# A change to a kernel

A Trainium2 kernel in raw Bass. Each change is traced through the code before it is run; then its result is given, and at the end why.

## The inputs

The reference program's inputs, by name, type and shape:

~~~text
x: float32 [2, 1024, 256]
ctx_1024: float32 [2, 77, 256]
mask_BxSxS2_ik1: int32 [2, 1024, 77]
L0_attn_Wq: float32 [256, 256]
L0_attn_Wk: float32 [256, 256]
L0_attn_Wv: float32 [256, 256]
L0_attn_rel_table: float32 [511, 16]
L0_attn_gamma: float32 [256]
L0_attn_beta: float32 [256]
L0_xattn_Wq: float32 [16, 256, 16]
L0_xattn_Wk: float32 [16, 256, 16]
L0_xattn_Wv: float32 [16, 256, 16]
L0_xattn_Wu: float32 [256, 256]
L0_xattn_bu: float32 [256]
L0_ffn_W1: float32 [8, 256, 1024]
L0_ffn_b1: float32 [8, 1024]
L0_ffn_W2: float32 [8, 1024, 256]
L0_ffn_b2: float32 [8, 256]
L0_ffn_gate_W: float32 [256, 8]
L0_ffn_shared_W: float32 [256, 256]
L0_ffn_shared_b: float32 [256]
L0_ffn_gamma: float32 [256]
L0_ffn_beta: float32 [256]
~~~

## The kernel

This version passes the check below. Parts that the changes do not touch are left out, as marked.

~~~python
from contextlib import ExitStack
import numpy as np
import concourse.bass as bass
from concourse import mybir
F32 = mybir.dt.float32
BF16 = mybir.dt.bfloat16
I32 = mybir.dt.int32
U32 = mybir.dt.uint32
ALU = mybir.AluOpType
ACT = mybir.ActivationFunctionType
AX = mybir.AxisListType
P = 128
# ... lines 13 to 16 left out
KC = D // P
# ... lines 18 to 45 left out
def decoder_layer(nc, x, ctx_in, mask, wq, wk, wv, rel_rows, attn_g, attn_b, xwq, xwk, xwv, xwu, xbu,
# ... lines 47 to 52 left out
    with scope:
# ... lines 54 to 72 left out
        before = sb("before", [P, P], BF16)
# ... lines 74 to 84 left out
        size_prod = sb("size_prod", [P, KC])[:, :]
# ... lines 86 to 97 left out
        head_rows = sb("head_rows", [P, 8])[:, :]
# ... lines 99 to 204 left out
        ps = scope.enter_context(nc.psum_tensor("ps", [P, 8, 512], F32))
# ... lines 206 to 220 left out
        bound_in, bound_ps, flag_set = sem("bound_in"), sem("bound_ps"), sem("flag_set")
# ... lines 222 to 251 left out
        proj = ([(kind, m, n) for m in range(KC) for kind in "qk" for n in range(4)]
                + [("v", b, n) for b in range(B) for n in range(4)])
        qk_at = [c for c, (kind, _, _) in enumerate(proj) if kind != "v"]
        v_at = [c for c, (kind, _, _) in enumerate(proj) if kind == "v"]
# ... lines 256 to 266 left out
        def needed(on, eng, which):
            eng.wait_ge(flag_set, which + 1)
            flag = on.alloc_register(f"flag_{which}_{on.engine.name}")
            on.reg_load(flag, flags[0:1, which:which + 1])
            return eng.If_ne(flag, 0)
        @block.sync
        def _(sp):
# ... lines 274 to 278 left out
            sp.dma_start(head_rows, consts["head_rows"]).then_inc(w_in, 16)
# ... lines 280 to 311 left out
            for q, c in enumerate(qk_at):
                kind, m, n = proj[c]
# ... lines 314 to 316 left out
                first = len(qk_at) // 2 + 1
                if q == first:
                    for i in range(4):
                        sp.wait_ge(parts_out[i], 16 * (len(qk_at) // 8))
# ... lines 321 to 324 left out
            def all_parts_out():
                for i in range(4):
                    sp.wait_ge(parts_out[i], 16 * (len(qk_at) // 4))
# ... lines 328 to 443 left out
        def _(pool):
# ... lines 445 to 460 left out
            pool.wait_ge(v_ready, len(v_at))
# ... lines 462 to 469 left out
                        if g >= 1:
                            pool.wait_ge(bias_ps, g)
                        if g >= 2:
                            nc.gpsimd.tensor_copy(t_grp[:, :], table[:, 512 + 64 * HG * g:512 + 64 * HG * g + TG])
                        for c in range(B):
                            last = nc.gpsimd.tensor_copy(v_bias[:, :, :, c, :], values_of(c, g))
                        last.then_inc(vb_ready, 1)
                    if n == 0:
                        for i in range(2):
                            pool.wait_ge(stk_in[i], 16 * NSTK)
                        nc.gpsimd.memset(k2_pad, 0.0).then_inc(work_zero, 1)
            def shift_batch(b, row):
                rows = x_sb[:, CP * b:CP * (b + 1), :]
                return nc.gpsimd.tensor_tensor(rows, rows, row.unsqueeze(1).to_broadcast([P, CP, D]), ALU.add)
            for b in range(B):
                pool.wait_ge(*((xh_ready, NT + CP), (second_ready, CP))[b])
                shift_batch(b, xbu_sb).then_inc(x_shifted, 1)
            pool.wait_ge(xs_zero, 16 * 9)
            def load_w2(e):
                pool.dma_start(w2_sb[:, e], w2[e].rearrange("(k p) n -> p k n", p=P)).then_inc(w2_in, 16)
            for ch in range(NT // CHUNK):
                if ch == NT // CHUNK - 1:
                    pool.wait_ge(x2_added, NT // 2)
                    load_w2(0)
                pool.wait_ge(slot_ready, ch + 1)
                for t in range(CHUNK * ch, CHUNK * (ch + 1)):
                    for k in range(2):
                        nc.gpsimd.indirect_dma_start(
                            out=xs_dram, out_offset=bass.IndirectOffsetOnAxis(ap=slot[:, k, t:t + 1], axis=0),
                            in_=xh[:, t, :], in_offset=None).then_inc(scattered, 16)
                pool.wait_ge(sg_read, 2 * (ch + 1))
                rows = acc[:, CHUNK * ch:CHUNK * (ch + 1), :]
                nc.gpsimd.tensor_tensor(rows, rows, shared_b_sb.unsqueeze(1).to_broadcast([P, CHUNK, D]), ALU.add)\
                    .then_inc(sh_added, 1)
                if ch == NT // CHUNK - 1:
                    for e in range(1, EXPERTS):
                        pool.wait_ge(w2_in, 16 * e)
                        load_w2(e)
            pool.wait_ge(sg_act, NT // 4)
            nc.gpsimd.tensor_scalar(acc, acc, 0.5, None, ALU.mult).then_inc(halved, 1)
            nc.gpsimd.tensor_tensor(x_sb[:, :, :], x_sb[:, :, :], ffn_b_sb.unsqueeze(1).to_broadcast([P, NT, D]),
                                    ALU.add).then_inc(x_shifted, 1)
            pool.wait_ge(moved_ready, 1)
            for i in range(2):
                pool.wait_ge(y_stored[i], 16 * ((SLOT_TILES + 1 - i) // 2))
            for n, (first, end) in enumerate(ROUNDS):
                for t in range(first, end):
                    for k in range(2):
                        nc.gpsimd.indirect_dma_start(
                            out=y_in[:, t, k, :], out_offset=None, in_=ys_dram,
                            in_offset=bass.IndirectOffsetOnAxis(ap=slot_y[:, k, t:t + 1], axis=0)).then_inc(y_landed[n], 16)
        @block.scalar
        def _(act):
            n_sqrt = [0]
            def sqrt_of_var(first, end):
                n_sqrt[0] += 1
                act.wait_ge(ln_var, n_sqrt[0])
                r = rstd[:, first:end]
                nc.scalar.activation(r, r, ACT.Sqrt).then_inc(ln_std, 1)
            def natural(b):
                act.wait_ge(xt_ready[b], CP // 2)
                for k in range(KC):
                    for o in range(2):
                        src = xt_tile[:, k, S * b + 64 * (1 - o):S * b + 64 * (1 - o) + 1]
                        dst = xt_nat[:, k, S * b + o:S * b + o + 1]
                        nc.scalar.copy(dims(dst, [2, CP], [16, 64]), dims(src, [P, CP], [1, 64])).then_inc(nat_ready, 1)
            sqrt_of_var(0, CP)
            for pair in range(CP // 2):
                act.wait_ge(xt_ps, pair + 1)
                nc.scalar.copy(xt_tile[:, :, 2 * P * pair:2 * P * (pair + 1)],
                               ps[:, 6 + pair % 2, :].rearrange("p (k n) -> p k n", k=KC)).then_inc(xt_ready[0], 1)
            sqrt_of_var(CP, NT)
            for b in range(B):
                natural(b)
            def first_part(q):
                act.wait_ge(proj_ps, qk_at[q] + 1)
                if q >= 4:
                    act.wait_ge(parts_out[q % 4], 16 * (q // 4))
                nc.scalar.copy(parts[:, q % 4, 0, :], ps[:, qk_at[q] % PB, :]).then_inc(part0, 1)
            def second_part(q):
# ... lines 550 to 555 stand in the diff
                                   ps[:, c % PB, :].rearrange("p (t f) -> p t f", t=2)).then_inc(v_ready, 1)
                else:
                    q = qk_at.index(c)
# ... lines 559 to 565 stand in the diff
                    for h in range(HG):
                        u = HG * st + h
                        if h == 0:
                            act.wait_ge(p_free, NKT * g + (st + 1))
                        act.wait_ge(s_ready, NKT * HG * g + (u + 1))
                        nc.scalar.activation(probs[:, st % 2, h, :],
                                             ps[:, 2 * (u % 2):2 * (u % 2) + 2, :].rearrange("p a n -> p (a n)"),
                                             ACT.Exp, scale=float(D) ** -0.5).then_inc(s_free, 1)
            def turned_outputs(ch):
                for k in range(KC):
                    act.wait_ge(o2_ps, KC * ch + k + 1)
                    nc.scalar.copy(o2_t[:, k, :], ps[:, 6 + k, :]).then_inc(o2t_ready, 1)
            def turned_rows3(ch):
                for p in range(2):
                    act.wait_ge(x3_ps, 2 * ch + p + 1)
                    nc.scalar.copy(x3_t[:, :, 256 * p:256 * (p + 1)],
                                   ps[:, 6 + p, :].rearrange("p (k n) -> p k n", k=KC)).then_inc(x3_ready, 1)
            def shared_results(ch):
                if ch == 0:
                    act.wait_ge(xs_zero, 16 * 9)
                for p in range(2):
                    act.wait_ge(sg_ps, 2 * ch + p + 1)
                    t = CHUNK * ch + 2 * p
                    nc.scalar.copy(acc[:, t:t + 2, :], ps[:, 7 - p, :].rearrange("p (t f) -> p t f", t=2)).then_inc(sg_read, 1)
            for ch in range(NT // CHUNK):
                b, i = divmod(ch, 2)
                if i == 0:
                    with needed(nc.scalar, act, 1 + b):
                        act.wait_ge(shift2_out[b], 48)
                for hg in range(NG):
                    for pr in range(2):
                        u = 8 * ch + 2 * hg + pr
                        act.wait_ge(s2_ready, u + 1)
                        if pr == 0 and NG * ch + hg >= 2:
                            act.wait_ge(pv2_done, NG * ch + hg - 1)
                        nc.scalar.activation(probs2[:, hg % 2, 2 * pr:2 * pr + 2, :], ps[0:CTX + 1, 2 * (u % 2):2 * (u % 2) + 2, :],
                                             ACT.Exp, scale=float(DH) ** -0.5).then_inc(s2_free, 1)
                        if ch == 0 and (hg, pr) == (3, 0):
                            act.wait_ge(second_shift, 1)
                            for t in range(CP, NT):
                                nc.scalar.activation(xh[:, t, :], x_sb[:, t, :], ACT.Identity, scale=rstd[:, t:t + 1],
                                                     bias=shift[:, t:t + 1]).then_inc(second_ready, 1)
                        if ch >= 1 and (hg, pr) == (0, 1):
                            turned_outputs(ch - 1)
                        if ch >= 1 and (hg, pr) == (3, 0):
                            turned_rows3(ch - 1)
                if ch >= 1:
                    shared_results(ch - 1)
                if b == 0:
                    for p in range(2):
                        act.wait_ge(x2_ps, NG + 2 * i + p + 1)
                        nc.scalar.copy(x2_t[:, :, 256 * p:256 * (p + 1)],
                                       ps[:, 6 + p, :].rearrange("p (k n) -> p k n", k=KC)).then_inc(x2_ready, 1)
                    for m in range(KC):
                        act.wait_ge(q2_ps, NG + KC * i + m + 1)
                        nc.scalar.copy(q2_t[1][:, m, 512 * i:512 * (i + 1)], ps[:, 6 + m, :]).then_inc(q2_ready, 1)
            turned_outputs(3)
            turned_rows3(3)
            shared_results(3)
            act.wait_ge(both_ready, NT // CHUNK)
            nc.scalar.activation(over[:, :], over[:, :], ACT.Exp).then_inc(pair_ready, 1)
            for q in range(NT // 4):
                act.wait_ge(sh_added, q + 1)
                nc.scalar.activation(acc[:, 4 * q:4 * q + 4, :], acc[:, 4 * q:4 * q + 4, :], ACT.Gelu).then_inc(sg_act, 1)
            def turned_rows(j, buf, n):
                act.wait_ge(xs_ps, n)
                nc.scalar.copy(xs_t[:, buf, :, :], ps[:, 7, 0:KC * P].rearrange("p (k n) -> p k n", k=KC)).then_inc(xs_ready, 1)
            def activate(n):
                act.wait_ge(h_sum, n)
                nc.scalar.activation(hid, hid, ACT.Gelu).then_inc(h_act, 1)
            turned_rows(0, 0, 1)
            turned_rows(1, 1, 2)
            activate(1)
            turned_rows(2, 0, 3)
            activate(2)
            def round_act(i):
                for o in range(2):
                    turned_rows(2 * i + (o + 3), 1 - o, 2 * i + (o + 4))
                    activate(2 * i + (o + 3))
            with act.Fori(0, SURE) as i:
# ... lines 646 to 667 left out
        def _(dve):
# ... lines 669 to 710 left out
            def first_rest(q):
                dve.wait_ge(part0, q + 1)
                nc.vector.tensor_tensor(rest[:, q % 4, :], ps[:, qk_at[q] % PB, :], parts[:, q % 4, 0, :],
# ... lines 714 to 718 left out
            def largest(q):
                kind, m, n = proj[qk_at[q]]
                nc.vector.tensor_reduce(sizes[:, m, "qk".index(kind), n:n + 1], parts[:, q % 4, 0, :], AX.X, ALU.max, apply_absolute_value=True)
            for q in range(len(qk_at)):
# ... lines 723 to 726 left out
            third_part(len(qk_at) - 1)
            def bound(scale, which, linked):
                nc.vector.tensor_tensor(size_prod, size[:, :, 0], size[:, :, 1], ALU.mult).then_inc(bound_in, 1)
                dve.wait_ge(bound_ps, which + 1)
                linked(nc.vector.tensor_copy(head_bound, ps[0:1, 7, 0:H]))
                linked(nc.vector.tensor_reduce(most[:, 0:1], head_bound, AX.X, ALU.max))
                nc.vector.tensor_scalar(flags[:, which:which + 1], most[:, 0:1], BOUND / scale, None, ALU.is_gt)\
                    .then_inc(flag_set, 1)
            dve.wait_ge(part2, len(qk_at))
# ... lines 736 to 750 left out
            with needed(nc.vector, dve, 0):
# ... lines 752 to 762 left out
                for i in range(4):
                    dve.wait_ge(parts_out[i], 16 * (len(qk_at) // 4))
# ... lines 765 to 796 left out
            for m in range(KC):
                for j in range(H // KC):
                    last = nc.vector.tensor_scalar(k2_pad[:, :, H // KC * m + j, 0:CTX],
                                                   ps[:, 6, B * CTX * m:B * CTX * (m + 1)].rearrange("p (b t) -> p b t", b=B),
                                                   head_rows[:, j:j + 1], None, ALU.mult)
# ... lines 802 to 1050 left out
            nc.vector.scalar_tensor_tensor(out=tile_row[:, :], in0=ended_n, scalar=float(REGION_TILES), in1=rowf,
                                           op0=ALU.mult, op1=ALU.add).then_inc(route_done, 1)
            link(nc.vector.scalar_tensor_tensor(out=delta, in0=base, scalar=float(P), in1=region, op0=ALU.mult, op1=ALU.subtract))
            link(nc.vector.tensor_tensor(moved, picks[:, :, :, :].rearrange("p k t e -> p (k t) e"),
                                         delta.unsqueeze(1).to_broadcast([P, 2 * NT, EXPERTS]), ALU.mult))
            link(nc.vector.tensor_reduce(move, moved, AX.X, ALU.add))
            nc.vector.tensor_tensor(slot_y[:, :, :].rearrange("p k t -> p (k t)"), move,
                                    place_f[:, :, :].rearrange("p k t -> p (k t)"), ALU.add).then_inc(moved_ready, 1)
            dve.wait_ge(pair_ready, 1)
            link(nc.vector.tensor_scalar(over_one[:, :], over[:, :], 1.0, None, ALU.add))
            link(nc.vector.reciprocal(weight[:, 0, :], over_one[:, :]))
            link(nc.vector.tensor_tensor(weight[:, 1, :], over[:, :], weight[:, 0, :], ALU.mult))
            dve.sem_inc(weights_set, 1)
            def sum_hidden(buf, n, nb):
                dve.wait_ge(h_ps, n)
                dve.wait_ge(b1_landed[buf], nb)
                nc.vector.tensor_tensor(hid, ps[:, 0:2, :].rearrange("p a n -> p (a n)"), b1_row[:, buf, :],
                                        ALU.add).then_inc(h_sum, 1)
            def turned_hidden(n):
                dve.wait_ge(ht_ps, n)
                nc.vector.tensor_copy(hid_t, ps[:, 4:6, :].rearrange("p a (k n) -> p (a k) n", n=P)).then_inc(ht_ready, 1)
            def result(buf, n, landed, stored=None):
                dve.wait_ge(y_ps, n)
                dve.wait_ge(b2_landed[buf], landed)
                if stored is not None:
                    dve.wait_ge(y_stored[buf], stored)
                nc.vector.tensor_tensor(y_sb[:, buf, :], ps[:, 6, 0:D], b2_row[:, buf, :], ALU.add).then_inc(y_ready, 1)
            sum_hidden(0, 1, 16)
            turned_hidden(1)
            sum_hidden(1, 2, 16)
            result(0, 1, 16)
            def round_dve(i, first=False):
                for o in range(2):
                    turned_hidden(2 * i + (o + 2))
                    sum_hidden(o, 2 * i + (o + 3), 16 * i + 32)
                    result(1 - o, 2 * i + (o + 2), 16 * i + 16 * (o + 1), None if first and o == 0 else 16 * i + 16 * o)
            round_dve(0, True)
            with dve.Fori(1, SURE) as i:
                round_dve(i)
            for i in range(SURE, PAIRS):
                may_run(nc.vector, dve, i, round_dve, lambda i: (
                    (h_sum, 2 * i + 2, 2), (ht_ready, 2 * i + 1, 2), (y_ready, 2 * i + 1, 2)))
            turned_hidden(SLOT_TILES - 1)
            sum_hidden(0, SLOT_TILES, 16 * (PAIRS + 2))
            result(1, SLOT_TILES - 1, 16 * (PAIRS + 1), 16 * PAIRS)
            turned_hidden(SLOT_TILES)
            result(0, SLOT_TILES, 16 * (PAIRS + 2), 16 * (PAIRS + 1))
            dve.wait_ge(halved, 1)
            dve.wait_ge(x_shifted, 2 + B)
            def finish(n):
                rows = slice(*ROUNDS[n])
                dve.wait_ge(out_normed, n + 1)
                tiles = ROUNDS[n][1] - ROUNDS[n][0]
                link(nc.vector.tensor_tensor(acc[:, rows, :], acc[:, rows, :], ffn_g_sb.unsqueeze(1).to_broadcast([P, tiles, D]), ALU.mult))
                nc.vector.tensor_tensor(x_sb[:, rows, :], x_sb[:, rows, :], acc[:, rows, :], ALU.add).then_inc(out_ready, 1)
            for n, (first, end) in enumerate(ROUNDS):
                tiles = range(first, end)
                dve.wait_ge(y_landed[n], 32 * (end - first))
                rows = slice(first, end)
                for t in tiles:
                    last = nc.vector.scalar_tensor_tensor(out=acc[:, t, :], in0=y_in[:, t, 1, :], scalar=weight[:, 1, t:t + 1],
                                                          in1=acc[:, t, :], op0=ALU.mult, op1=ALU.add)
                link(last)
                dve.wait_ge(y_weighted, n + 1)
                link(nc.vector.tensor_tensor(acc[:, rows, :], acc[:, rows, :], y_in[:, rows, 0, :], ALU.add))
                for t in tiles:
                    last = nc.vector.bn_stats(stats[:, t, :], acc[:, t, :])
                link(last)
                for t in tiles:
                    last = nc.vector.bn_aggr(mv[:, t, :], stats[:, t, :])
                link(last)
                r = rstd[:, first:end]
                nc.vector.tensor_scalar(r, mv[:, first:end, 1], 1e-5, None, ALU.add).then_inc(ln_var, 1)
                dve.wait_ge(ln_std, B + n + 1)
                link(nc.vector.reciprocal(r, r))
                nc.vector.scalar_tensor_tensor(out=shift[:, rows], in0=mv[:, rows, 0], scalar=-1.0, in1=r, op0=ALU.mult, op1=ALU.mult)\
                    .then_inc(out_moments, 1)
                if n >= 1:
                    finish(n - 1)
            finish(len(ROUNDS) - 1)
# ... lines 1131 to 1136 stand in the diff
                    b, n = divmod(pair - 2, CP // 2)
                    pe.wait_ge(xt_ready[b], n + 1)
                for k in range(KC):
                    for j in range(2):
                        last = nc.tensor.transpose(ps[:, 6 + pair % 2, 256 * k + P * j:256 * k + P * (j + 1)],
                                                   xh[:, 2 * pair + j, P * k:P * (k + 1)], ident[:, :])
                last.then_inc(xt_ps, 1)
            def project(c):
                kind, m, n = proj[c]
                if c >= PB:
                    if proj[c - PB][0] == "v":
                        pe.wait_ge(v_ready, v_at.index(c - PB) + 1)
                    else:
                        pe.wait_ge(rest1, qk_at.index(c - PB) + 1)
                if c == 0:
                    pe.wait_ge(xt_ready[0], CP // 2)
                if c == 2:
                    pe.wait_ge(xt_ready[1], CP // 2)
                if c == proj.index(("k", 0, 0)):
                    pe.wait_ge(nat_ready, 4 * B)
                bank = ps[:, c % PB, :]
                if kind == "v":
                    for j in range(2):
                        t = S * m + P * (2 * n + j)
                        for k in range(KC):
                            last = nc.tensor.matmul(bank[:, D * j:D * (j + 1)], xt_nat[:, k, t:t + P], wv_sb[:, k, :],
                                                    start=(k == 0), stop=(k == KC - 1))
                else:
                    w, src = (wq_sb, xt_tile) if kind == "q" else (wk_sb, xt_nat)
                    for k in range(KC):
                        last = nc.tensor.matmul(bank, w[:, k, P * m:P * (m + 1)], src[:, k, 512 * n:512 * (n + 1)],
                                                start=(k == 0), stop=(k == KC - 1))
                last.then_inc(proj_ps, 1)
            for pair in range(CP // 2):
                turn_pair(pair)
            for c in range(2):
                project(c)
# ... lines 1174 to 1193 stand in the diff
                        pe.wait_ge(max_in[b], 16 * (NSTK - 1) * g + 16 * (NSTK - 1))
                        for h in range(HG):
                            for t in range(CP):
                                u = CP * (HG * b + h) + t
                                pe.wait_ge(max_read, B * HG * CP * g + (u + 1))
                                for half in range(2):
                                    last = nc.tensor.matmul(ps[:, 2 * (u % 2) + half, :], q_stk[b][0:96, h, P * t:P * (t + 1)],
                                                            k_stk[b][0:96, h, 512 * half:512 * (half + 1)], start=True, stop=True)
                                last.then_inc(max_ps, 1)
                pe.wait_ge(max_read, B * HG * CP * NG + 2)
                turn_maxima(row_max, NT, max_tr)
            def context(part):
                if part == 0:
                    pe.wait_ge(late_in, 16 * LATE_DMAS)
                    pe.wait_ge(table_in, 16 * 8)
                    for b in range(B):
                        for k in range(KC):
                            at = (CTX + 1) * (KC * b + k)
                            last = nc.tensor.transpose(ps[:, 6, at:at + CTX], ctx_sb[:, b, P * k:P * (k + 1)], ident[0:CTX, 0:CTX])
                    last.then_inc(ctx_ps, 1)
                elif part == 1:
                    pe.wait_ge(ctx_ready, 1)
                    for m in range(KC):
                        for k in range(KC):
                            last = nc.tensor.matmul(ps[:, 6, B * CTX * m:B * CTX * (m + 1)], xwk_sb[:, k, P * m:P * (m + 1)],
                                                    ctx_t[:, :, k, 0:CTX], start=(k == 0), stop=(k == KC - 1))
                    last.then_inc(kv2_ps, 1)
                elif part == 2:
                    pe.wait_ge(kv2_ready, 1)
                    for b in range(B):
                        for k in range(KC):
                            last = nc.tensor.matmul(ps[0:CTX + 1, 6, D * b:D * (b + 1)], ctx_t[:, b, k, :], xwv_sb[:, k, :],
                                                    start=(k == 0), stop=(k == KC - 1))
                    last.then_inc(kv2_ps, 1)
                elif part == 3:
                    pe.wait_ge(kv2_ready, 2)
                    pe.wait_ge(hide_ready, 1)
                if part in (3, 4):
                    if part == 4:
                        pe.wait_ge(hide_out, 1)
                    bank = ps[0:CTX + 1, 6, :].bitcast(BF16)
                    for t in range(CP):
                        last = nc.tensor.transpose(bank[:, P * t:P * (t + 1)], hide[:, CP * (part - 3) + t, :], ident_bf[:, :])
                    last.then_inc(hide_ps, 1)
            def turn_group(n, half):
                if half == 0:
                    pe.wait_ge(o_out, n + 1)
                for c in range(4):
                    last = nc.tensor.transpose(ps[:, 6 + half, P * c:P * (c + 1)], o_t[:, 512 * half + P * c:512 * half + P * (c + 1)],
                                               ident[:, :])
                if half == 1:
                    last.then_inc(o_tr, 1)
            def values(n, buf, st, half):
                if st < 0:
                    buf = 1 - buf
                if half == 0:
                    pe.wait_ge(s_free, NKT * HG * n + (HG * (st + 1) + 2))
                    if st == 0:
                        pe.wait_ge(vg_ready, n + 1)
                if st == 0:
                    pe.wait_ge((o_half, o_out)[half], n + 1)
                kt = st % NKT
                for h in range(HG):
                    last = nc.tensor.matmul(ps[32 * h:32 * h + 32, 4 + half, :], v_grp[buf][:, kt, h, :],
                                            probs[:, kt % 2, h, 512 * half:512 * (half + 1)],
                                            start=(kt == 0), stop=(kt == NKT - 1), tile_position=(0, 32 * h))
                if half == 1:
                    last.then_inc(p_free, 1)
                elif kt == NKT - 1:
                    last.then_inc(half_in, 1)
            pe.sem_inc(p_free, 2)
            def attention(b, g, buf):
                n = NG * b + g
                def scores(st, h):
                    if st == 0 and h == 0:
                        pe.wait_ge(stk_in[buf], 8 * NSTK * n + (16 - 8 * buf) * NSTK)
                    u = HG * st + h
                    pe.wait_ge(s_free, NKT * HG * n + (u + 1))
                    for half in range(2):
                        last = nc.tensor.matmul(ps[:, 2 * (u % 2) + half, :], k_stk[buf][:, h, P * st:P * (st + 1)],
# ... lines 1274 to 1445 left out
            for ch in range(NT // CHUNK):
                b, i = divmod(ch, 2)
                n = NG * ch
                if i == 0:
# ... lines 1450 to 1452 left out
                    head_bounds(1 + b)
# ... lines 1454 to 1578 left out
def constants():
# ... lines 1580 to 1589 left out
    c["head_rows"] = (p[:, None] // DH == np.arange(8)[None, :]).astype(np.float32)
# ... lines 1591 to 1619 left out
~~~

## The check

Each version is built for the chip and then run in the instruction-level simulator with its race detector on. The run must end, and the outputs must be finite and agree with the reference within bounds. A version can fail by a data race, a semaphore race, a deadlock, NaN or inf, wrong values, a read of memory that it has not written, or a refusal by the build. The simulator fills memory that was never written with NaN and refuses most reads of bytes that still belong to an earlier tile.

## Change 1, to the kernel above

~~~diff
--- before.py
+++ after.py
@@ -550,6 +550,8 @@
                 act.wait_ge(rest1, q + 1)
                 nc.scalar.copy(parts[:, q % 4, 1, :], rest[:, q % 4, :]).then_inc(part1, 1)
             for c, (kind, m, n) in enumerate(proj):
+                if c == v_at[0]:
+                    second_part(len(qk_at) - 1)
                 if kind == "v":
                     act.wait_ge(proj_ps, c + 1)
                     nc.scalar.copy(v_sb[:, m, 2 * n:2 * n + 2, :],
@@ -559,7 +561,6 @@
                     first_part(q)
                     if q >= 1:
                         second_part(q - 1)
-            second_part(len(qk_at) - 1)
             act.sem_inc(s_free, 2)
             with act.Fori(0, B * NG) as g:
                 for st in range(NKT):
@@ -1131,6 +1132,12 @@
         @block.tensor
         def _(pe):
             pe.wait_ge(w_in, 16 * 13)
+            def head_bounds(which):
+                pe.wait_ge(bound_in, which + 1)
+                for m in range(KC):
+                    last = nc.tensor.matmul(ps[0:1, 7, 8 * m:8 * m + 8], size_prod[:, m:m + 1], head_rows,
+                                            start=True, stop=True)
+                last.then_inc(bound_ps, 1)
             def turn_pair(pair):
                 pe.wait_ge(xh_ready, 2 * pair + 2)
                 if pair >= 2:
@@ -1174,20 +1181,15 @@
             for pair in range(CP // 2, NT // 2):
                 turn_pair(pair)
             for c in range(2, len(proj)):
+                if c == len(proj) - 2:
+                    head_bounds(0)
                 project(c)
             pe.wait_ge(rest1, len(qk_at))
             pe.wait_ge(v_ready, len(v_at))
-            def head_bounds(which):
-                pe.wait_ge(bound_in, which + 1)
-                for m in range(KC):
-                    last = nc.tensor.matmul(ps[0:1, 7, 8 * m:8 * m + 8], size_prod[:, m:m + 1], head_rows,
-                                            start=True, stop=True)
-                last.then_inc(bound_ps, 1)
             def turn_maxima(maxima, tiles, into):
                 for t in range(tiles):
                     last = nc.tensor.transpose(ps[0:H, 4 + t // 4, P * (t % 4):P * (t % 4 + 1)], maxima[:, t, :], ident[:, :])
                 last.then_inc(into, 1)
-            head_bounds(0)
             with needed(nc.tensor, pe, 0):
                 with pe.Fori(0, NG) as g:
                     for b in range(B):
~~~

### Trace

1. The hunks in order.
   - ACT loop: `second_part(len(qk_at) - 1)` now runs at `c == v_at[0]`. It touches `rest`, `parts`, `rest1` and `part1`.
   - After that loop: the old call is removed, so `act.sem_inc(s_free, 2)` follows the last v copy.
   - PE top: `head_bounds` is defined earlier. It uses PSUM bank 7, `size_prod`, `head_rows`, `bound_in` and `bound_ps`.
   - PE projection loop: `head_bounds(0)` is called before `project(len(proj) - 2)`. The old definition and call after the `rest1` and `v_ready` waits are gone.

2. Sizes. Two 256-column groups fill a 512-word bank in `"p (k n) -> p k n", k=KC`, so KC = 2. `row_max, NT` and the halves of 512 fit B = 2, CP = 8, NT = 16. `proj` has 2·2·4 = 16 q/k entries (c = 0..15) and 8 v entries (c = 16..23). The call lands before c = 22; `v_at[0]` is 16.

3. ACT order. At c = 0 it runs `first_part(0)`; at c = 8, `first_part(8)` and `second_part(7)`; at c = 15, `first_part(15)` and `second_part(14)`; at c = 16, `second_part(15)` and then the v copy. `part1` still counts 1..16 in the same order, and `part0` is unaffected. The moved call reads `rest[:, 3]` after `rest1 >= 16` and writes `parts[:, 3, 1]`, whose slot `first_part(15)` already cleared with `parts_out[3] >= 48`.

4. Can ACT hang at `rest1 >= 16`? `first_rest(15)` on DVE waits for `part0 >= 16`, which `first_part(15)` gives before this point. PE reaches c = 15 without any v copy. `first_part(15)` stood ahead of every v copy in the old order too, so its store waits cannot rest on `v_ready`. No printed cycle there.

5. Can PE hang in `head_bounds(0)`? It needs `bound_in >= 1`, which DVE gives after `part2 >= 16`. That needs the last third part, hence `part1 = 16`, now issued by ACT before the v copies. Had only the PE call moved, `part1 = 16` would wait for v copies 22 and 23 and close a cycle; the ACT hunk breaks it. DVE lines 736 to 750 are left out; no printed line makes them wait for a v copy.

6. Bank 7 before the write. `turn_pair` used banks 6 and 7; pair 7's evacuation is closed by `pe.wait_ge(xt_ready[1], CP // 2)` at c = 2. Any q/k use of bank 7 is behind `part2 >= 16`, since `first_rest` was its last reader.

7. Bank 7 after the write. Could project(22) or project(23) overwrite it while DVE reads `ps[0:1, 7, 0:H]`? The bank is `c % PB`, and PB's value is left out. The branch `proj[c - PB][0] == "v"` is reachable only if 23 − PB ≥ 16, so PB ≤ 7; banks 6 and 7 serving `turn_pair` fits PB = 6. Then c = 22 and 23 take banks 4 and 5. With 8 the last project would collide, but that branch would be dead code. The printed lines favour 6.

8. Project(22) with PB = 6 waits for `v_ready >= 1`, project(23) for 2. ACT reaches those copies after step 3's call, so both arrive. `turn_maxima` also writes banks 4 to 7, but inside `needed`, which waits for `flag_set`, set after DVE's linked read of bank 7.

9. Operands. `head_rows` is loaded on `w_in`, and PE's first line waits for 16·13; no removed wait concerned that load. `size_prod` is written before `bound_in` rises. The Trainium skill makes a semaphore on the producing instruction a completion signal, and `then_inc` sits on the multiply itself. DVE rewrites `size_prod` for which = 1 only after `bound_ps >= 1`.

10. Removed order: `bound_ps`, `flag_set` and the last part stores used to imply that all v copies were done. Who leaned on that? PE still passes `rest1` 16 and `v_ready` 8 before attention. Pool has its own `v_ready` wait. SP can now finish the part stores while PE still reads `xt_nat` and `wv_sb`. SP's mid-loop wait at q = 9 suggests stack loading already overlapped projections, though its DMAs are not printed. Address sharing among buffers is left out.

11. `s_free` rises by 2 after the last v copy issues; issue is not completion, but PE's `v_ready >= 8` and `rest1 >= 16` guard those banks.

12. Weighing: the riskiest new access is DVE's bank 7 read beside projects 22 and 23, closed by bank `c % PB` with PB below 8. The possible cycle is closed by the moved `second_part`. A hidden alias or bank count leaves some chance of a data race. The forecast is a pass.

Verdict before the run: it passes the check (chance of passing: 77 in 100).

### Result

The version passed the check.

## Why change 1 passed

A near version deadlocked:

~~~text
DeadlockException: Deadlock detected!
simulate(): machine quiescent with 49 timeline(s) still parked — deadlock:
  core 0 I-1141: parked on SemWait { wait: SyncWait { sync_type: semaphore, id: 118, ant_name: Some("v_ready"), wait_mode: sem_ge_imm, wait_value: Some(8), wait_reg: None }, receive_overhead_ns: 8 }
  core 0 I-149: parked on SemWait { wait: SyncWait { sync_type: semaphore, id: 117, ant_name: Some("part2"), wait_mode: sem_ge_imm, wait_value: Some(16), wait_reg: None }, receive_overhead_ns: 0 }
[cut]
~~~

From that version to this one:

~~~diff
--- before.py
+++ after.py
@@ -551,4 +551,6 @@
                 nc.scalar.copy(parts[:, q % 4, 1, :], rest[:, q % 4, :]).then_inc(part1, 1)
             for c, (kind, m, n) in enumerate(proj):
+                if c == v_at[0]:
+                    second_part(len(qk_at) - 1)
                 if kind == "v":
                     act.wait_ge(proj_ps, c + 1)
@@ -560,5 +562,4 @@
                     if q >= 1:
                         second_part(q - 1)
-            second_part(len(qk_at) - 1)
             act.sem_inc(s_free, 2)
             with act.Fori(0, B * NG) as g:
~~~

The change moves `head_bounds(0)` ahead of the last two projections, so PE blocks at `pe.wait_ge(bound_in, which + 1)` before c = 22. The place most easily broken is the chain behind that wait. `bound_in` rises on DVE only after `dve.wait_ge(part2, len(qk_at))`, that is 16, and the last third part presumably needs the last `second_part` on ACT.

In the near version that call stands after the whole `proj` loop. ACT must then first pass `act.wait_ge(proj_ps, c + 1)` for c = 22, and PE issues that projection only after `head_bounds(0)`. PE waits for DVE, DVE for ACT, ACT for PE.

The message fits: one instruction is parked on `part2` with wait value 16, another on `v_ready` with 8, which fits Pool's wait for `len(v_at)`; PE's own wait of that value stands behind `head_bounds(0)`, so PE has not reached it. The ACT and PE waits are not in the uncut part, so that they close the cycle is read from the code.

The line that prevents it is `if c == v_at[0]:` with `second_part(len(qk_at) - 1)`: at c = 16 ACT needs only `rest1` 16, which rests on `part0` 16, already issued. In the kernel before the change, `head_bounds(0)` came after all projections, so the late call was harmless. The rule comes from the code: an engine's queue stops at an unmet wait.

On a chip. No chip run of this version is shown, and a pass in the simulator leaves that open.

The trace in hindsight. The forecast was right, and step 5 decided it: it named the very cycle of the near version and the ACT hunk that breaks it. Step 7 rested on a value of `PB` inferred from the reachable branch `proj[c - PB][0] == "v"`, and steps 5 and 10 on left-out DVE and SP lines. The pass settles that no race on bank 7 and no further cycle was found in the simulator; it does not show the value of `PB`.

To carry over. When a wait is moved earlier on one engine, follow its semaphore back through every engine and check that no producer sits in a queue behind work the waiting engine has yet to issue; a producer may have to move with it.
